# A change to a kernel

A Trainium2 kernel in raw Bass. Each change is traced through the code before it is run; then its result is given, and at the end why.

## The inputs

From the reference program:

~~~python
kernel_name = 'mk_prb_d2_jaxref_r8_9b33fd'
~~~

The reference program's inputs, by name, type and shape:

~~~text
L0_attn_x: float32 [16, 256, 128]
L0_attn_proj_mat: float32 [8, 128]
L0_attn_wq: float32 [128, 128]
L0_attn_bq: float32 [128]
L0_attn_wk: float32 [128, 128]
L0_attn_bk: float32 [128]
L0_attn_wv: float32 [128, 128]
L0_attn_bv: float32 [128]
L0_attn_wo: float32 [128, 128]
L0_attn_bo: float32 [128]
L0_attn_ln1_g: float32 [128]
L0_attn_ln1_b: float32 [128]
L0_attn_w1: float32 [128, 512]
L0_attn_b1: float32 [512]
L0_attn_w2: float32 [512, 128]
L0_attn_b2: float32 [128]
L0_attn_ln2_g: float32 [128]
L0_attn_ln2_b: float32 [128]
L0_ffn_Wqkv: float32 [6, 128, 3072]
L0_ffn_q_scale: float32 [6, 64]
L0_ffn_k_scale: float32 [6, 64]
L0_ffn_Wo: float32 [6, 1024, 128]
L0_ffn_ln_g: float32 [6, 128]
L0_ffn_ln_b: float32 [6, 128]
L0_ffn_W1: float32 [6, 128, 682]
L0_ffn_b1: float32 [6, 682]
L0_ffn_W2: float32 [6, 341, 128]
L0_ffn_b2: float32 [6, 128]
L1_attn_attention_mask: int32 [8, 512]
L1_attn_Wq: float32 [128, 128]
L1_attn_bq: float32 [128]
L1_attn_Wk: float32 [128, 128]
L1_attn_bk: float32 [128]
L1_attn_Wv: float32 [128, 128]
L1_attn_bv: float32 [128]
L1_attn_Wd: float32 [128, 128]
L1_attn_bd: float32 [128]
L1_attn_gamma: float32 [128]
L1_attn_beta: float32 [128]
L1_ffn_W_gate: float32 [128, 8]
L1_ffn_W_in: float32 [8, 128, 512]
L1_ffn_b_in: float32 [8, 512]
L1_ffn_W_out: float32 [8, 512, 128]
L1_ffn_b_out: float32 [8, 128]
~~~

## The kernel

This version passes the check below. Parts that the changes do not touch are left out, as marked.

~~~python
from contextlib import ExitStack
import numpy as np
import concourse.bass as bass
from concourse import mybir
F32 = mybir.dt.float32
F32R = mybir.dt.float32r
BF16 = mybir.dt.bfloat16
I32 = mybir.dt.int32
ALU = mybir.AluOpType
ACT = mybir.ActivationFunctionType
AX = mybir.AxisListType.X
B, N, D = 16, 256, 128
P = 128
DEPTH, HEADS, DH, WIN = 6, 16, 64, 32
INNER = HEADS * DH
# ... lines 16 to 18 left out
NW = N // WIN
QKVW = 3 * INNER
SCL = QKVW
RAWW = QKVW + 4 * DH
# ... lines 23 to 40 left out
        self.live = not isinstance(self.n, int) or 0 <= self.n < NTURN
# ... lines 42 to 45 left out
        self.n, self.live = self.m.n * 4 + self.k, self.m.live
def layers_phase(nc, layer_qk, layer_w, consts, XF):
    ctx = ExitStack()
    with ctx:
# ... lines 50 to 56 left out
        ROT = sb("rotary", [P, 2, 2, 2, DH])
        CS = sb("rotary_scaled", [P, 2, 2, 2, DH])
        XHI = [sb(f"x_shifted_hi{i}", [P, N], F32R) for i in range(2)]
        XLO = [sb(f"x_shifted_lo{i}", [P, N], F32R) for i in range(2)]
# ... lines 61 to 63 left out
        QT = sb("q_t", [P, NC_, N])
# ... lines 65 to 67 left out
        VT = sb("v_tokens", [P, 2, 2, NC_, DH])
        V2 = sb("v_by_window", [P, NW, 2, NC_, DH])
        O = sb("attn_out", [P, 512])
        OT = sb("attn_out_t", [P, NC_, N])
# ... lines 72 to 75 left out
        ZS, ZC, XN = sb("y_shifted", [P, N]), sb("y_centered", [P, N]), sb("y_normed", [P, N])
        DG = sb("rstd_diag", [P, 2, P])
        ZQ = DG
        GG = sb("gate", [P, HCH, N])
        NMX = sb("neg_max", [P, 8], F32R)
        SM, RS = sb("row_sum", [P, 8]), sb("row_rsum", [P, 8])
# ... lines 82 to 89 left out
        TP, S, A, X = ps("ps_qk_t"), ps("ps_scores"), ps("ps_attention"), ps("ps_tail")
        W1B = (PJ[1][:, 0:512], PJ[1][:, 512:1024], X[:])
# ... lines 92 to 100 left out
        wo_half, wo_mm, resid1, zs_built, mean_mm, centered, z_sq, var_mm = (sem(x) for x in (
            "wo_half", "wo_mm", "resid1", "zs_built", "mean_mm", "centered", "z_sq", "var_mm"))
# ... lines 103 to 107 left out
        QK_PIECES = ((0, 0, 0), (0, 1, 1), (1, 0, 0), (1, 1, 1))
# ... lines 109 to 120 left out
        def _(sp):
# ... lines 122 to 133 left out
            def tile0(m):
# ... lines 135 to 138 left out
                for h in range(2):
                    k = DH * h
                    sp.dma_start(V2[k + WIN:k + DH, 0, h], VT[0:WIN, 0, h]).then_inc(v2_in, 16)
                    for w in range(1, 4):
                        sp.dma_start(V2[k:k + DH, w, h], VT[WIN * (w - 1):WIN * (w + 1), 0, h]).then_inc(v2_in, 16)
            def tile1(m):
# ... lines 145 to 148 left out
                for h in range(2):
                    k = DH * h
                    sp.dma_start(V2[k + WIN:k + DH, 4, h], VT[0:WIN, 1, h]).then_inc(v2_in, 16)
                    sp.dma_start(V2[k:k + WIN, 4, h], V2[k + WIN:k + DH, 3, h]).then_inc(v2_in, 16)
                    for w in range(1, 4):
                        sp.dma_start(V2[k:k + DH, 4 + w, h], VT[WIN * (w - 1):WIN * (w + 1), 1, h]).then_inc(v2_in, 16)
# ... lines 155 to 173 left out
        def _(pe):
# ... lines 175 to 230 left out
            def score(g):
                if not g.live:
                    return
                base = TILE0 - WIN if g.t == 0 else HALO
                after(pe, exped, g.n)
                mm(S[:].rearrange("p (c k) -> p c k", k=P), IDR[:], MASKR[:, g.t:g.t + 1, :].broadcast_to([P, 4, P]), start=True, stop=False,
                   skip_group_check=True)
                pe.wait_ge(qt_out, g.n + 1)
                pe.wait_ge(kt_out, g.n * 2 + 2)
                if g.t == 1:
                    pe.wait_ge(halo, g.m.n * 2 + g.half + 1)
                for c in range(4):
                    for w in range(4):
                        q, k = g.t * P + WIN * w, base + WIN * w
                        last = mm(S[WIN * w:WIN * w + WIN, c * P:(c + 1) * P], QT[:, 4 * g.half + c, q:q + WIN],
                                  KD[:, :, 4 * g.half + c, k:k + 2 * WIN], start=False, stop=True, skip_group_check=True)
                last.then_inc(scores, 1)
            def shift(g):
                if g.live:
                    pe.wait_ge(nmax, g.n + 1)
                    mm(S[:].rearrange("p (a e) -> p a e", e=DH), IDR[:], NMX[:].unsqueeze(2).broadcast_to((P, 8, DH)), start=False, stop=True,
                       skip_group_check=True).then_inc(shifted, 1)
            def probs_t(g):
                if g.live:
                    pe.wait_ge(exped, g.n + 1)
                    after(pe, ot_out, g.n)
                    for c in range(4):
                        last = nc.tensor.transpose(A[:, c * P:(c + 1) * P], E[:, g.k % 2, c * P:(c + 1) * P], IDENT[:])
                    last.then_inc(pt_mm, 1)
            def pv(g):
                if not g.live:
                    return
                pe.wait_ge(pt_out, g.n + 1)
                pe.wait_ge(v2_in, g.m.n * V2DMA + (V2TILE0 if g.t == 0 else V2DMA))
                for c in range(4):
                    for w in range(4):
                        o = c * P
                        last = mm(A[WIN * w:WIN * w + WIN, o:o + P], PT[:, o + WIN * w:o + WIN * w + WIN],
                                  V2[:, 4 * g.t + w, :, 4 * g.half + c, :], start=True, stop=True)
                last.then_inc(pv_mm, 1)
            def out_t(g):
                if g.live:
                    pe.wait_ge(o_norm, g.n + 1)
                    for c in range(4):
                        last = nc.tensor.transpose(A[:, c * P:(c + 1) * P], O[:, c * P:(c + 1) * P], IDENT[:])
                    last.then_inc(ot_mm, 1)
            def wo_first(m):
                if m.live:
                    pe.wait_ge(ot_out, m.n * 4 + 4)
                    pe.wait_ge(resid2, m.n + (B - 1))
                    for c in range(4):
                        last = mm(X[:, 0:N], W[:, O_WO + c * P:O_WO + (c + 1) * P], OT[:, c, :], start=(c == 0), stop=False)
                    last.then_inc(wo_half, 1)
            def wo_second(m):
                if m.live:
                    for c in range(4, NC_):
                        last = mm(X[:, 0:N], W[:, O_WO + c * P:O_WO + (c + 1) * P], OT[:, c, :], start=False, stop=(c == NC_ - 1))
                    last.then_inc(wo_mm, 1)
# ... lines 289 to 295 stand in the diff
                    pe.wait_ge(z_sq, m.n + 1)
                    for t in range(2):
                        last = mm(X[:, 2 * t:2 * t + 2], ZQ[:, t, :], MEAN[:, 0:2], start=True, stop=True)
                    last.then_inc(var_mm, 1)
            def rstd_rows(m, projected):
                if m.live:
                    pe.wait_ge(diag, m.n + 1)
                    if projected.live:
                        pe.wait_ge(resid1, projected.n + 1)
                    mm(X[:, 0:N], MEAN[:], DG[:].rearrange("p a b -> p (a b)"), start=True, stop=True).then_inc(bc_mm, 1)
            def hidden(m, j):
                for r in range(2):
                    k = r * HCH + j
                    last = mm(W1B[j][:, r * N:(r + 1) * N], W[:, O_W1 + k * P:O_W1 + (k + 1) * P], XN[:], start=True, stop=True)
                last.then_inc(w1_mm, 1)
            def hidden01(m, front):
                if m.live:
                    pe.wait_ge(affine, m.n + 1)
                    pe.wait_ge(rot, front.n * 8 + 4 if front.live else NTURN * 8)
                    hidden(m, 0)
                    hidden(m, 1)
            def hidden2(m, varied):
                if m.live:
                    if varied.live:
                        pe.wait_ge(arg_ln, varied.n + 1)
                    hidden(m, 2)
            def mix(m):
                if m.live:
                    pe.wait_ge(hid, m.n * HCH + HCH)
                    for j in range(HCH):
                        last = mm(X[:, 0:N], W[:, O_W2 + j * P:O_W2 + (j + 1) * P], GG[:, j, :], start=(j == 0), stop=(j == HCH - 1))
                    last.then_inc(w2_mm, 1)
            def first():
                q0(Batch(0, 0))
            def turn(layer, j):
                now, n1, n2 = Batch(layer, j), Batch(layer, j + 1), Batch(layer, j + 2)
                w, e, h = Batch(layer, j - 1), Batch(layer, j - 2), Batch(layer, j - 3)
                gt, gs, ga = ([Group(layer, j, s - d) for s in range(4)] for d in (1, 2, 3))
                score(gs[0])
                probs_t(ga[0])
                q_t(gt[0])
                if j == B - 1 and more(layer):
                    pe.wait_ge(split, layer * 6 + 10)
                k0(n1)
# ... lines 340 to 348 stand in the diff
                q1(n1)
                mean(e)
                shift(gs[1])
                pv(ga[1])
                k_t(gt[1])
                out_t(ga[1])
                if j == 3 and (not isinstance(layer, int) or layer > 0):
                    pe.wait_ge(w_in, layer * 16 + 16)
                hidden01(h, n1)
                variance(e)
                score(gs[2])
                probs_t(ga[2])
                q_t(gt[2])
                hidden2(h, e)
                shift(gs[2])
                pv(ga[2])
                k_t(gt[2])
                k1(n1, h)
                mix(h)
                out_t(ga[2])
                if j == B - 1 and more(layer):
                    pe.wait_ge(split, layer * 6 + 12)
                v0(n1)
                score(gs[3])
                probs_t(ga[3])
                q_t(gt[3])
                if j == B + 1 and more(layer):
                    pe.wait_ge(wo_in, layer * 16 + 32)
                wo_first(w)
                shift(gs[3])
                pv(ga[3])
                k_t(gt[3])
                if j == B - 2 and more(layer):
                    pe.wait_ge(split, layer * 6 + 8)
                q0(n2)
                out_t(ga[3])
                wo_second(w)
            pe.wait_ge(const_in, 48)
            pe.wait_ge(setup, NSETUP)
            pe.wait_ge(wo_in, 16)
            pe.wait_ge(w_in, 16)
            pe.wait_ge(split, 6)
            turns(pe, first, turn)
        @block.scalar
        def _(act):
            a = nc.scalar.activation
            def high_part(m):
                if m.live:
                    after(act, proj_v, m.n * 2 - 2)
                    act.wait_ge(resid2, m.n + 1)
                    a(XHI[m.p][0:64, :], XF[0:64, m.b, :], ACT.Copy).then_inc(x_hi, 1)
                    a(XHI[m.p][64:P, 1:N], XF[64:P, m.b, 0:N - 1], ACT.Copy).then_inc(x_hi, 1)
            def square(m, i):
                if m.live:
                    act.wait_ge(proj_qk, m.n * 4 + i + 1)
                    after(act, sumsq, m.n * 4 + i)
                    a(SQ[:], PJ[i % 2][:], ACT.Square).then_inc(squared, 1)
# ... lines 406 to 411 left out
            def k_t_out(g):
                if not g.live:
                    return
                base = TILE0 if g.t == 0 else TILE1
                act.wait_ge(tk_mm, g.n + 1)
                after(act, scores, g.n - 3)
                if g.t == 0:
                    after(act, halo, g.m.n * 2 - 1 + g.half)
                for h in range(2):
                    r = slice(DH * h, DH * h + DH)
                    a(KD[r, h, 4 * g.half:4 * g.half + 4, base:base + P], TP[r, :].rearrange("p (c k) -> p c k", k=P),
                      ACT.Copy).then_inc(kt_out, 1)
            def halo_copy(m, half):
                if m.live:
                    act.wait_ge(kt_out, m.n * 8 + 2 * half + 2)
                    after(act, scores, m.n * 4 - 1 + half)
                    a(KD[:, :, 4 * half:4 * half + 4, HALO:HALO + WIN], KD[:, :, 4 * half:4 * half + 4, HALO - WIN:HALO],
                      ACT.Copy).then_inc(halo, 1)
            def exps(g):
                if g.live:
                    act.wait_ge(shifted, g.n + 1)
                    after(act, pt_mm, g.n - 1)
                    after(act, esum, g.n - 1)
                    a(E[:, g.k % 2, :], S[:], ACT.Exp, scale=8.0).then_inc(exped, 1)
            def probs_t_out(g):
                if g.live:
                    act.wait_ge(pt_mm, g.n + 1)
                    after(act, pv_mm, g.n)
                    a(PT[:], A[:], ACT.Copy).then_inc(pt_out, 1)
            def out_t_out(g):
                if g.live:
                    act.wait_ge(ot_mm, g.n + 1)
                    after(act, wo_half if g.half == 0 else wo_mm, g.m.n)
                    a(OT[:, 4 * g.half:4 * g.half + 4, g.t * P:(g.t + 1) * P], A[:].rearrange("p (c k) -> p c k", k=P),
                      ACT.Copy).then_inc(ot_out, 1)
            def values_out(m, t):
                if m.live:
                    act.wait_ge(proj_v, m.n * 2 + t + 1)
                    after(act, v2_in, m.n * V2DMA - V2DMA + V2TILE0 if t == 0 else m.n * V2DMA)
                    a(VT[:, t].rearrange("p h c e -> p (h c e)"), PJ[0][:], ACT.Copy).then_inc(v_out, 1)
            def centered_sq(m):
                if m.live:
                    act.wait_ge(centered, m.n + 1)
                    a(ZQ[:].rearrange("p t k -> p (t k)"), ZC[:], ACT.Square).then_inc(z_sq, 1)
            def scale_bias(m):
                if m.live:
                    act.wait_ge(normed, m.n + 1)
                    a(XN[:], XN[:], ACT.Identity, scale=W[:, O_VEC + V_G:O_VEC + V_G + 1],
                      bias=W[:, O_VEC + V_B:O_VEC + V_B + 1]).then_inc(affine, 1)
            def gate(m, j):
                if m.live:
                    if j == 0:
                        after(act, w2_mm, m.n)
                    act.wait_ge(w1_mm, m.n * HCH + j + 1)
                    a(GG[:, j, :], W1B[j][:, N:2 * N], ACT.Gelu,
                      bias=W[:, O_VEC + V_B1 + HCH + j:O_VEC + V_B1 + HCH + j + 1]).then_inc(gated, 1)
            def first():
                act.sem_inc(resid2, B)
                high_part(Batch(0, 0))
                square(Batch(0, 0), 0)
            def turn(layer, j):
                now, n1, n2 = Batch(layer, j), Batch(layer, j + 1), Batch(layer, j + 2)
                e, h = Batch(layer, j - 2), Batch(layer, j - 3)
                gt, gs, ga = ([Group(layer, j, s - d) for s in range(4)] for d in (1, 2, 3))
# ... lines 476 to 483 stand in the diff
                    act.wait_ge(w_in, layer * 16 + 16)
                scale_bias(h)
# ... lines 486 to 494 stand in the diff
                probs_t_out(ga[2])
# ... lines 496 to 502 stand in the diff
                out_t_out(ga[2])
                values_out(n1, 0)
                probs_t_out(ga[3])
                q_t_out(gt[3])
                exps(gs[3])
                halo_copy(now, 1)
                k_t_out(gt[3])
                square(n2, 0)
                out_t_out(ga[3])
            act.wait_ge(setup, NSETUP)
            act.wait_ge(w_in, 16)
            turns(act, first, turn)
        @block.gpsimd
        def _(pool):
            tt = nc.gpsimd.tensor_tensor
            def low_part(m, before):
                if not m.live:
                    return
                pool.wait_ge(x_hi, m.n * 2 + 2)
                after(pool, proj_v, m.n * 2 - 2)
                after(pool, before[0], before[1])
                tt(XLO[m.p][0:64, :], XF[0:64, m.b, :], XHI[m.p][0:64, :].bitcast(F32), ALU.subtract).then_inc(x_lo, 1)
                tt(XLO[m.p][64:P, 1:N], XF[64:P, m.b, 0:N - 1], XHI[m.p][64:P, 1:N].bitcast(F32), ALU.subtract).then_inc(x_lo, 1)
                pool.wait_ge(x_lo, m.n * 2 + 2)
            def add_terms(m, i):
                if m.live:
                    u = U[m.p][:, i // 2, i % 2, :]
                    pool.wait_ge(rot, m.n * 8 + 2 * i + 2)
                    tt(u, u, TB[:], ALU.add).then_inc(added, 1)
            def scale(m, k):
                if not m.live:
                    return
                t, half = k // 2, k % 2
                pool.wait_ge(added, m.n * 4 + 2 * t + 2)
                pool.wait_ge(rn, m.n + 1)
                u = U[m.p][:, t, :, 512 * half:512 * half + 512].rearrange("p x (h e) -> p x h e", e=DH)
                r = RN[m.p][:, 0:64].rearrange("p (j h) -> p j h", h=HEADS)[:, 2 * t:2 * t + 2, 8 * half:8 * half + 8]
                tt(u, u, r.unsqueeze(3).broadcast_to((P, 2, 8, DH)), ALU.mult).then_inc(scaled, 1)
            def first():
                low_part(Batch(0, 0), (setup, 0))
            def turn(layer, j):
                now, n1, n2 = Batch(layer, j), Batch(layer, j + 1), Batch(layer, j + 2)
                scale(now, 0)
                add_terms(n1, 0)
                scale(now, 1)
                add_terms(n1, 1)
                scale(now, 2)
                add_terms(n1, 2)
                low_part(n2, (added, n1.n * 4 + 3))
                scale(now, 3)
                add_terms(n1, 3)
            nc.gpsimd.memset(V2[:], 0.0).then_inc(setup, 1)
            nc.gpsimd.memset(KD[:], 0.0).then_inc(setup, 1)
            pool.wait_ge(setup, NSETUP)
            turns(pool, first, turn)
        @block.vector
        def _(dve):
            tt, stt, ts, cp = nc.vector.tensor_tensor, nc.vector.scalar_tensor_tensor, nc.vector.tensor_scalar, nc.vector.tensor_copy
            dve.wait_ge(const_in, 48)
            cp(MASKR[:].rearrange("p a b -> p (a b)"), TB[:, 0:2 * P]).then_inc(setup, 1)
            cp(IDR[:], IDENT[:]).then_inc(setup, 1)
            nc.vector.memset(MEAN[:], 1.0 / D).then_inc(setup, 1)
            nc.vector.memset(ZS[:], 0.0).then_inc(setup, 1)
            nc.vector.memset(ARG[:], 1.0).then_inc(setup, 1)
            nc.vector.memset(TINY[:], 1e-24).then_inc(setup, 1)
            dve.wait_ge(setup, 8)
            for i in range(2):
                cp(XHI[i][64:P, 0:1], ZS[64:P, 0:1]).then_inc(setup, 1)
                cp(XLO[i][64:P, 0:1], ZS[64:P, 0:1]).then_inc(setup, 1)
            dve.wait_ge(setup, NSETUP)
            def divide(layer, x, sem, used):
                o = slice(x * INNER, (x + 1) * INNER)
                dve.wait_ge(raw_in, layer * 16 + 16)
                after(dve, sem, used)
                cp(HI[:, o], RAW[:, o]).then_inc(split, 1)
                dve.wait_ge(split, layer * 6 + 2 * x + 1)
                tt(LO[:, o], RAW[:, o], HI[:, o].bitcast(F32), ALU.subtract).then_inc(split, 1)
            def tables(layer):
                dve.wait_ge(raw_in, layer * 16 + 16)
                scl = RAW[:, SCL:SCL + 4 * DH].rearrange("p (u x) -> p u x", u=1).broadcast_to([P, 2, 4 * DH])
                tt(CS[:].rearrange("p t a b e -> p t (a b e)"), ROT[:].rearrange("p t a b e -> p t (a b e)"), scl, ALU.mult).then_inc(cs_built, 1)
                dve.wait_ge(cs_built, layer + 1)
# ... lines 585 to 600 stand in the diff
                if m.live:
                    dve.wait_ge(squared, m.n * 4 + i + 1)
                    if i == 0:
                        after(dve, arg_qk, m.n)
                    nc.vector.reduce_sum(SS[:, 16 * i:16 * i + 16], SQ[:].rearrange("p (h e) -> p h e", e=DH), AX).then_inc(sumsq, 1)
            def row_max(g):
                if g.live:
                    dve.wait_ge(scores, g.n + 1)
                    nc.vector.tensor_reduce(NMX[:], S[:].rearrange("p (a e) -> p a e", e=DH), AX, ALU.max, negate=True).then_inc(nmax, 1)
            def row_sum(g):
                if g.live:
                    dve.wait_ge(exped, g.n + 1)
                    nc.vector.reduce_sum(SM[:], E[:, g.k % 2, :].rearrange("p (a e) -> p a e", e=DH), AX).then_inc(esum, 1)
                    dve.wait_ge(esum, g.n + 1)
                    nc.vector.reciprocal(RS[:], SM[:]).then_inc(rsum, 1)
            def norm_out(g):
                if g.live:
                    dve.wait_ge(pv_mm, g.n + 1)
                    after(dve, ot_mm, g.n)
                    dve.wait_ge(rsum, g.n + 1)
                    tt(O[:].rearrange("p (a e) -> p a e", e=DH), A[:].rearrange("p (a e) -> p a e", e=DH),
                       RS[:].unsqueeze(2).broadcast_to((P, 8, DH)), ALU.mult).then_inc(o_norm, 1)
            def variance_arg(m):
                if m.live:
                    dve.wait_ge(var_mm, m.n + 1)
                    ts(ARG[:, 64:66], X[:, 0:4].rearrange("p (t u) -> p t u", u=2)[:, :, 0], 1e-5, 1.0 / (D * D), ALU.add, ALU.mult).then_inc(arg_ln, 1)
            def newton(m, e):
                if not m.live and not e.live:
                    return
                if m.live:
                    dve.wait_ge(sumsq, m.n * 4 + 4)
                    tt(ARG[:, 0:64], SS[:], TINY[:, 0:1].broadcast_to((P, 64)), ALU.max).then_inc(arg_qk, 1)
                if e.live:
                    dve.wait_ge(arg_ln, e.n + 1)
                if m.live:
                    dve.wait_ge(arg_qk, m.n + 1)
                yi = YR[:].bitcast(I32)
                for k in range(CH):
                    if k > 0:
                        dve.wait_ge(chain, m.n * CH + k)
                    if k == 0:
                        ins = ts(yi, ARG[:].bitcast(I32), 1, None, ALU.arith_shift_right)
                    elif k == 1:
                        ins = ts(yi, yi, -1.0, RSQRT_SEED, ALU.mult, ALU.add)
                    elif k % 3 == 2:
                        ins = tt(RT[:], YR[:], YR[:], ALU.mult)
                    elif k % 3 == 0:
                        ins = stt(RT[:], RT[:], -0.5, ARG[:], ALU.mult, ALU.mult)
                    elif k < CH - 1:
                        ins = stt(YR[:], RT[:], 1.5, YR[:], ALU.add, ALU.mult)
                    else:
                        after(dve, scaled, m.n * 4 - 4 if m.live else (m.n - 1) * 4 if m.n <= NTURN + 1 else NTURN * 4)
                        ins = stt(RN[m.p][:], RT[:], 1.5, YR[:], ALU.add, ALU.mult).then_inc(rn, 1)
                    if k < CH - 1:
                        ins.then_inc(chain, 1)
                    else:
                        dve.sem_inc(chain, 1)
            def rstd_diag(m, turned):
                if m.live:
                    dve.wait_ge(rn, turned.n + 1)
                    after(dve, bc_mm, m.n)
                    tt(DG[:], IDENT[:].unsqueeze(1).broadcast_to((P, 2, P)), RN[turned.p][:, 64:66].unsqueeze(2).broadcast_to((P, 2, P)),
                       ALU.mult).then_inc(diag, 1)
# ... lines 664 to 678 stand in the diff
                    dve.wait_ge(bc_mm, m.n + 1)
                    dve.wait_ge(centered, m.n + 1)
                    tt(XN[:], ZC[:], X[:, 0:N], ALU.mult).then_inc(normed, 1)
            def glu(m, j):
                if m.live:
                    dve.wait_ge(gated, m.n * HCH + j + 1)
                    stt(GG[:, j, :], W1B[j][:, 0:N], W[:, O_VEC + V_B1 + j:O_VEC + V_B1 + j + 1], GG[:, j, :],
                        ALU.add, ALU.mult).then_inc(hid, 1)
            def finish(m):
                if m.live:
                    dve.wait_ge(w2_mm, m.n + 1)
                    stt(XF[:, m.b, :], X[:, 0:N], W[:, O_VEC + V_B2:O_VEC + V_B2 + 1], XF[:, m.b, :], ALU.add, ALU.add).then_inc(resid2, 1)
# ... lines 691 to 728 stand in the diff
                newton(n1, e)
                rstd_diag(e, n1)
            tables(0)
            for x in range(3):
                divide(0, x, proj_v, 0)
            turns(dve, lambda: None, turn)
BLK = 512
NBLK = B * N // BLK
RH, RD, RM = 16, 8, 128
ROUND = 12582912.0
TWO_PI = 6.2831850
CHAIN = 11
NORM_STEPS = 15
A_WQ, A_WK, A_WV, A_WO, A_W1, A_W2 = 0, 128, 256, 384, 512, 1024
A_BV, A_VEC = 1536, 1664
(AV_BQ, AV_BK, AV_BO, AV_G1, AV_B1, AV_G2, AV_B2, AV_BH, AV_BOUT) = (0, 1, 2, 3, 4, 5, 6, 7, 11)
AW = A_VEC + 12
def layer_norm(nc, S, tag):
    class LN:
        pass
    ln = LN()
    mean, cent, sq, var, arg, chain, out = (S(f"{tag}_{x}") for x in ("mean", "cent", "sq", "var", "arg", "chain", "out"))
    ln.out, ln.cent = out, cent
    tt, stt, ts = nc.vector.tensor_tensor, nc.vector.scalar_tensor_tensor, nc.vector.tensor_scalar
    def pe_mean(eng, q, src, M, bank):
        nc.tensor.matmul(bank, M[:], src, start=True, stop=True).then_inc(mean, 1)
    def pe_var(eng, q, M, ZQ, bank):
        eng.wait_ge(sq, q + 1)
        nc.tensor.matmul(bank, M[:], ZQ[:], start=True, stop=True).then_inc(var, 1)
    def act(eng, q, ZC, ZQ):
        eng.wait_ge(cent, q + 1)
        nc.scalar.activation(ZQ[:], ZC[:], ACT.Square).then_inc(sq, 1)
    def dve(eng, q, a, b, src, ZC, X2, YR, RT, bank, eps, dst, g=None, bias=None):
        yi = YR[:].bitcast(I32)
        for k in range(a, b):
            if k == 0:
                eng.wait_ge(mean, q + 1)
                tt(ZC[:], src, bank, ALU.subtract).then_inc(cent, 1)
            elif k == 1:
                eng.wait_ge(var, q + 1)
                ts(X2[:], bank, eps, None, ALU.add).then_inc(arg, 1)
            elif k < 13:
                if k == 2:
                    eng.wait_ge(arg, q + 1)
                else:
                    eng.wait_ge(chain, q * CHAIN + k - 2)
                if k == 2:
                    ins = ts(yi, X2[:].bitcast(I32), 1, None, ALU.arith_shift_right)
                elif k == 3:
                    ins = ts(yi, yi, -1.0, RSQRT_SEED, ALU.mult, ALU.add)
                elif k % 3 == 1:
                    ins = tt(RT[:], YR[:], YR[:], ALU.mult)
                elif k % 3 == 2:
                    ins = stt(RT[:], RT[:], -0.5, X2[:], ALU.mult, ALU.mult)
                else:
                    ins = stt(YR[:], RT[:], 1.5, YR[:], ALU.add, ALU.mult)
                ins.then_inc(chain, 1)
            elif k == 13:
                eng.wait_ge(chain, q * CHAIN + CHAIN)
                tt(dst, ZC[:], YR[:], ALU.mult).then_inc(out, 2 if g is None else 1)
            elif g is not None:
                eng.wait_ge(out, 2 * q + 1)
                ts(dst, dst, g, bias, ALU.mult, ALU.add).then_inc(out, 1)
    ln.pe_mean, ln.pe_var, ln.act, ln.dve = pe_mean, pe_var, act, dve
    return ln
def features_phase(nc, xT, attn_w, consts, XF, x_attn):
    ctx = ExitStack()
    with ctx:
# ... lines 797 to 806 left out
        X = sb("x", [P, BLK])
# ... lines 808 to 848 left out
        def _(sp):
# ... lines 850 to 852 left out
            sp.dma_start(X[:], xT[:, 0, :]).then_inc(x_in, 16)
            sp.dma_start(XQ[:], xT[:, 0, :]).then_inc(xq_in, 16)
            sp.wait_ge(ln.cent, 1)
            sp.dma_start(X[:], xT[:, 1, :]).then_inc(x_in, 16)
            sp.sem_inc(y_free, 1)
            with sp.Fori(1, NBLK - 1) as i:
                sp.wait_ge(ln.cent, 2 * i + 1)
                sp.dma_start(X[:], xT[:, i + 1, :]).then_inc(x_in, 16)
# ... lines 861 to 874 left out
        def _(pe):
            mm = nc.tensor.matmul
            def norm_part(p, t):
                if t == 18:
                    pe.wait_ge(x_in, 16 * p + 16)
                    ln.pe_mean(pe, 2 * p, X[:], MEAN, NORMB)
                if t == 20:
                    ln.pe_var(pe, 2 * p, MEAN, ZQ, NORMB)
                if t == 25:
                    pe.wait_ge(ln.out, 4 * p + 2)
                    ln.pe_mean(pe, 2 * p + 1, XF2(XF, p), MEAN, NORMB)
# ... lines 886 to 914 left out
            def turn(i, has_tail, has_next):
# ... lines 916 to 923 left out
                def use(t):
# ... lines 925 to 932 left out
                    else:
                        j, g = (t - 16) // 4, (t - 16) % 4
                        for s in range(2):
                            for r in range(2):
                                last = mm(AB[32 * g:32 * g + 32, s * N:(s + 1) * N], KVP[:, s, 2 * j + r, 32 * g:32 * g + 32],
                                          FT[:, t % 2, r, s * N:(s + 1) * N], start=(j == 0 and s == 0 and r == 0), stop=True,
# ... lines 939 to 1035 left out
        def _(dve):
            tt, stt, ts, cp = nc.vector.tensor_tensor, nc.vector.scalar_tensor_tensor, nc.vector.tensor_scalar, nc.vector.tensor_copy
# ... lines 1038 to 1041 left out
            ts(PBF[:], PB[:], float(1.0 / (np.sqrt(RD) * 2 * np.pi)), None, ALU.mult).then_inc(setup, 2)
# ... lines 1043 to 1048 left out
            def norm_part(p, t):
                if t in FIRST:
                    if t == 19:
                        dve.wait_ge(x_in, 16 * p + 16)
                    ln.dve(dve, 2 * p, *FIRST[t], X[:], ZC, X2, YR, RT, NORMB, 1e-5, XF2(XF, p))
                if t in SECOND:
                    if t == 26:
                        dve.wait_ge(ln.out, 4 * p + 2)
                    ln.dve(dve, 2 * p + 1, *SECOND[t], XF2(XF, p), ZC, X2, YR, RT, NORMB, 1e-5, X2N[:], vec(AV_G1), vec(AV_B1))
            def tail_part(q, t):
                if t == 2:
                    dve.wait_ge(wo_done, q + 1)
                    dve.wait_ge(y_free, q + 1)
                    stt(Y[:], G[:], vec(AV_BO), XF2(XF, q), ALU.add, ALU.add).then_inc(y_done, 1)
# ... lines 1063 to 1066 left out
                if t == 19:
                    dve.wait_ge(w2_mm, q + 1)
                    stt(Y[:], G[:], vec(AV_BOUT), Y[:], ALU.add, ALU.add).then_inc(xo, 1)
                if t == 20:
                    dve.wait_ge(xo, 2 * q + 1)
                    dve.wait_ge(xq_in, 16 * q + 16)
                    tt(Y[:], Y[:], XQ[:], ALU.add).then_inc(xo, 1)
# ... lines 1074 to 1079 left out
            def turn(i, has_tail, has_next):
                dve.wait_ge(proj, 3 * i + 3)
                for c in range(4):
                    out = bass_diag(VP, c)
                    tt(out, G[:, c * P:(c + 1) * P].rearrange("p (g j d) -> p j g d", g=4, j=4),
                       W[:, A_BV:A_BV + P].rearrange("p (g j d) -> p j g d", g=4, j=4), ALU.add).then_inc(vpad, 1)
                for t in range(NTILE):
# ... lines 1087 to 1091 left out
                    ts(RA[:, b, :].bitcast(I32), RR[:, b, :].bitcast(I32), 0x7FFFFFFF, None, ALU.bitwise_and).then_inc(fabs, 1)
# ... lines 1093 to 1097 left out
def XF2(XF, i):
    return XF[:].rearrange("p (i s) t -> p i (s t)", s=2)[:, i, :]
# ... lines 1100 to 1110 left out
def experts_phase(nc, x_attn, attn_w, gate_w, w_in, b_in, w_out, b_out, consts, XF, out):
    ctx = ExitStack()
    with ctx:
# ... lines 1114 to 1129 left out
        XN = sb("x_normed", [P, BLK])
# ... lines 1131 to 1201 left out
        def _(pe):
# ... lines 1203 to 1205 left out
            def attention(i, t):
# ... lines 1207 to 1231 left out
                if t == 17:
                    pe.wait_ge(kv_heads, i + 1)
                    for s in range(2):
                        mm(NUM[:, s * N:(s + 1) * N], NUMW[:, s, :], Q[:, s * N:(s + 1) * N], start=True, stop=True)
                        last = mm(DEN[:, s * N:(s + 1) * N], DENW[:, s, :], Q[:, s * N:(s + 1) * N], start=True, stop=True)
# ... lines 1237 to 1321 left out
        def _(dve):
            tt, stt, ts, cp = nc.vector.tensor_tensor, nc.vector.scalar_tensor_tensor, nc.vector.tensor_scalar, nc.vector.tensor_copy
# ... lines 1324 to 1333 left out
            def row(o):
                return W[:, o:o + P].rearrange("p (u d) -> p u d", u=1).broadcast_to([P, NT, P])
# ... lines 1336 to 1340 left out
            def attention(i, t):
# ... lines 1342 to 1348 left out
                if t == 0:
                    dve.wait_ge(x_in, 16 * i + 16)
                    tt(X1[:], XA[:], XF2(XF, i), ALU.add).then_inc(x1_done, 1)
# ... lines 1352 to 1359 left out
                if t == 10:
                    dve.wait_ge(q_mm, i + 1)
                    ts(QM[:], G[:], vec(CV_BQ), 0.0, ALU.add, ALU.min).then_inc(q_min, 1)
                    step(ts(Q[:], G[:], vec(CV_BQ), 0.0, ALU.add, ALU.max))
                    dve.wait_ge(k_mm, i + 1)
                    step(tt(tokens(KR), tokens(KB), row(C_BK), ALU.add))
                if t == 11:
                    chained()
                    ts(KM[:], KR[:], 0.0, None, ALU.min).then_inc(k_min, 1)
                    dve.wait_ge(gate_mm, i + 1)
                    step(cp(GL[:].rearrange("p c e -> p (c e)"), KV[:, 384:384 + NT * E_]))
                if t == 12:
                    chained()
                    dve.wait_ge(v_mm, i + 1)
                    step(tt(VE[:, :, 0:P], tokens(VB), row(C_BV), ALU.add))
# ... lines 1375 to 1377 left out
                    tt(GD[:].rearrange("p (c u) -> p c u", u=1), TOPV[:, :, 1:2], TOPV[:, :, 0:1], ALU.subtract).then_inc(gate_diff, 1)
                    for c in range(NT):
                        step(nc.vector.max_index(out=TOPI[:, c, :], in_max=TOPV[:, c, :], in_values=GL[:, c, :]))
                if t == 14:
                    dve.wait_ge(q_exp, i + 1)
                    tt(Q[:], Q[:], QE[:], ALU.add).then_inc(q_done, 1)
                    dve.wait_ge(k_exp, i + 1)
                    dve.wait_ge(q_done, i + 1)
                    stt(KE[:], KR[:], 0.0, KM[:], ALU.max, ALU.add).then_inc(kv_in, 1)
                    chained()
                    step(cp(TOPF[:], TOPI[:]))
                if t == 16:
                    dve.wait_ge(kv_mm, i + 1)
                    step(ts(KS[:], KV[:, 0:2 * VW].rearrange("p (s w) -> p s w", s=2)[:, :, P], 1e-6, None, ALU.add))
                    for s in range(2):
                        step(tt(NUMW[:, s, :], KV[:, s * VW:s * VW + P], HEADMASK[:], ALU.mult))
                    chained()
                    step(ts(DENW[:, 0, :], HEADMASK[:], KS[:, 0:1], None, ALU.mult))
                    step(ts(DENW[:, 1, :], HEADMASK[:], KS[:, 1:2], None, ALU.mult))
# ... lines 1397 to 1399 left out
                    step(ts(GW[:, 0, :], GE[:], 1.0, None, ALU.add))
# ... lines 1401 to 1403 left out
                    step(tt(GW[:, 1, :], GW[:, 0, :], GE[:], ALU.mult))
                if t == 17:
                    chained()
                    for c in range(NT):
                        step(ts(CA[:, c, :], IOTA[:], TOPF[:, c, 0:1], GW[:, 0, c:c + 1], ALU.is_equal, ALU.mult))
                        step(ts(CB[:, c, :], IOTA[:], TOPF[:, c, 1:2], GW[:, 1, c:c + 1], ALU.is_equal, ALU.mult))
                    chained()
                    tt(CA[:], CA[:], CB[:], ALU.add).then_inc(comb, 1)
                if t == 18:
# ... lines 1413 to 1416 left out
                    tt(CTX[:], NUM[:], RD_[:], ALU.mult).then_inc(ctx_done, 1)
                if t == 20:
                    dve.wait_ge(wd_mm, i + 1)
                    stt(HS[:], G[:], vec(CV_BD), XN[:], ALU.add, ALU.add).then_inc(res, 1)
# ... lines 1421 to 1431 left out
                if t == 30:
                    dve.wait_ge(ln.out, 4 * i + 4)
                    tt(AT[:], AT[:], X1[:], ALU.add).then_inc(r_done, 1)
                    assert k[0] == CSTEPS, k[0]
            def turn(i, has_next):
                after(dve, y_acc, SLOTS * i)
                dve.wait_ge(x_hi, i + 1)
                tt(XLO[:], XN[:], XHI[:].bitcast(F32), ALU.subtract).then_inc(x_lo, 1)
# ... lines 1440 to 1445 left out
                def add(e, c):
# ... lines 1447 to 1450 left out
                    stt(Y[:, c, :], YB[e % 2][:, c * P:(c + 1) * P], CE[:, c, e:e + 1], Y[:, c, :], ALU.mult, ALU.add).then_inc(y_acc, 1)
                for t in range(SLOTS):
                    e, m = t // HM, t % HM
                    if e > 1:
                        add(e - 2, m)
                    if has_next:
                        attention(i + 1, t)
                for e in (E_ - 2, E_ - 1):
                    for c in range(NT):
                        add(e, c)
                dve.wait_ge(y_acc, SLOTS * (i + 1))
            def split_w_in():
# ... lines 1463 to 1465 left out
                tt(WILO[:], WI[:], WIHI[:].bitcast(F32), ALU.subtract).then_inc(wi_split, 1)
            blocks(dve, attention, turn, split_w_in)
HD1 = D // HEADS
def constant_tables():
    half = np.arange(0, DH, 2, dtype=np.float32)
    inv_freq = (np.float32(1) / np.power(np.float32(10000), half / np.float32(DH))).astype(np.float32)
    t = np.arange(N, dtype=np.float32)
    freqs = np.tile(t[:, None] * inv_freq[None, :], (1, 2))
    base = ((half + np.float32(0.4 * DH)) / np.float32(1.4 * DH)).astype(np.float32)
    scale = np.tile(np.power(base[None, :], ((t - N // 2) / np.float32(WIN // 2))[:, None]).astype(np.float32), (1, 2))
    cos, sin = np.cos(freqs).astype(np.float32), np.sin(freqs).astype(np.float32)
    sign = np.where(np.arange(DH) < DH // 2, -1, 1).astype(np.float32)
    rotary = np.zeros((N, 2, 2, DH), np.float32)
    for s, k in enumerate((scale, (np.float32(1) / scale).astype(np.float32))):
        rotary[:, s, 0] = cos * k
        rotary[:, s, 1] = sin * sign * k
    rotary = rotary.reshape(2, P, 4 * DH).transpose(1, 0, 2).reshape(P, 8 * DH)
# ... lines 1483 to 1488 left out
    return dict(rotary=rotary, mask=np.repeat(window_mask[:, :, None], 2, 2).reshape(P, 4 * DH), ident=np.eye(P, dtype=np.float32),
                head_mask=np.kron(np.eye(HEADS), np.ones((HD1, HD1))).astype(np.float32),
                iota=np.tile(np.arange(E_, dtype=np.float32), (P, 1)))
def swap_halves(a):
    return a.reshape(*a.shape[:-1], -1, 2, DH // 2)[..., ::-1, :].reshape(a.shape)
def layers_layout(Wqkv, q_scale, k_scale, Wo, ln_g, ln_b, W1, b1, W2, b2):
# ... lines 1495 to 1498 left out
    qkv[:DEPTH, :, 2 * INNER:SCL] = v.reshape(DEPTH, P, NC_, 2, DH).transpose(0, 1, 3, 2, 4).reshape(DEPTH, P, INNER)
    for i, w in enumerate((q_scale, swap_halves(q_scale), k_scale, swap_halves(k_scale))):
        qkv[:DEPTH, :, SCL + i * DH:SCL + (i + 1) * DH] = w[:, None, :]
# ... lines 1502 to 1534 left out
def projection_layout(proj):
    out = np.zeros((P, 4, 4, RM), np.float32)
    for h in range(HEADS):
        out[HD1 * h:HD1 * (h + 1), h % 4, h // 4] = proj
    return out.reshape(P, HEADS * RM)
def kernel(**inputs):
# ... lines 1541 to 1559 left out
    out = nc.dram_tensor("out_0_dram", (B, N, D), F32, kind="ExternalOutput").ap()
# ... lines 1561 to 1563 left out
def build(nc, aps, out):
    x_attn = nc.dram_tensor("x_attn", (P, NBLK, BLK), F32, kind="Internal").ap()
    out_tokens = out.rearrange("b t d -> (b t) d").rearrange("(i c p) d -> p i c d", c=NT, p=P)
    with nc.sbuf_tensor("stream", [P, B, N], F32) as XF:
        features_phase(nc, aps["x"], aps["features_w"], aps, XF, x_attn)
        layers_phase(nc, aps["layer_qk"], aps["layer_w"], aps, XF)
        experts_phase(nc, x_attn, aps["mixing_w"], aps["gate_w"], aps["expert_in"], aps["expert_b_in"],
                      aps["expert_out"], aps["expert_b_out"], aps, XF, out_tokens)
~~~

## The check

Each version is built for the chip and then run in the instruction-level simulator with its race detector on. The run must end, and the outputs must be finite and agree with the reference within bounds. A version can fail by a data race, a semaphore race, a deadlock, NaN or inf, wrong values, a read of memory that it has not written, or a refusal by the build. The simulator fills memory that was never written with NaN and refuses most reads of bytes that still belong to an earlier tile. The race detector takes semaphore waits and drains, with what follows from them, as order. Queue order serves between TensorE's matmuls and transposes, except in the row-tile case below; on another engine it does not order a compute instruction's write after an earlier compute instruction's read, whatever the distance. It also counts as data races, when nothing orders them, two engines on one PSUM bank and 32-partition quadrant, reads included; two matmuls from different row tiles of one tiling mode into one bank and quadrant; and two Pool instructions in which different Q7 cores both read or both write the same 16 partitions, the cores being counted from each operand's start partition. A wait on an engine's compute instruction covers its earlier compute instructions. Most reads of SBUF or PSUM bytes last written under another tensor's name are refused, padding included.

## Change 1, to the kernel above

~~~diff
--- before.py
+++ after.py
@@ -289,7 +289,7 @@
             def mean(m):
                 if m.live:
                     after(pe, normed, m.n)
-                    pe.wait_ge(zs_built, m.n * 3 + 3)
+                    pe.wait_ge(zs_built, m.n * 2 + 2)
                     mm(X[:, 0:N], MEAN[:], ZS[:], start=True, stop=True).then_inc(mean_mm, 1)
             def variance(m):
                 if m.live:
@@ -340,9 +340,9 @@
                 shift(gs[0])
                 pv(ga[0])
                 k_t(gt[0])
-                rstd_rows(h, e)
                 out_t(ga[0])
                 v1(now, n1)
+                rstd_rows(h, e)
                 score(gs[1])
                 probs_t(ga[1])
                 q_t(gt[1])
@@ -476,8 +476,8 @@
                 probs_t_out(ga[0])
                 q_t_out(gt[0])
                 exps(gs[0])
+                k_t_out(gt[0])
                 square(n1, 1)
-                k_t_out(gt[0])
                 out_t_out(ga[0])
                 values_out(now, 1)
                 if j == 3 and (not isinstance(layer, int) or layer > 0):
@@ -486,9 +486,10 @@
                 probs_t_out(ga[1])
                 q_t_out(gt[1])
                 exps(gs[1])
-                square(n1, 2)
                 centered_sq(e)
                 k_t_out(gt[1])
+                high_part(n2)
+                square(n1, 2)
                 out_t_out(ga[1])
                 gate(h, 0)
                 gate(h, 1)
@@ -496,7 +497,6 @@
                 q_t_out(gt[2])
                 gate(h, 2)
                 exps(gs[2])
-                high_part(n2)
                 k_t_out(gt[2])
                 halo_copy(now, 0)
                 square(n1, 3)
@@ -585,16 +585,20 @@
             def swapped(b):
                 a = PJ[b][:, DH // 2:DH // 2 + 1]
                 return bass.AP(tensor=a.tensor, offset=a.offset, ap=[list(a.ap[0]), [DH, HEADS], [-(DH // 2), 2], [1, DH // 2]])
-            def rotate(m, i):
+            def cosines(m, i):
                 if not m.live:
                     return
                 t, x, b = QK_PIECES[i]
                 dve.wait_ge(squared, m.n * 4 + i + 1)
                 after(dve, tk_mm if x else tq_mm, m.n * 4 - 6 + 2 * t)
                 cos = CS[:, t, x, 0, :].unsqueeze(1).broadcast_to((P, HEADS, DH))
-                sin = CS[:, t, x, 1, :].rearrange("p (a b) -> p a b", a=2).unsqueeze(1).broadcast_to((P, HEADS, 2, DH // 2))
                 tt(U[m.p][:, t, x, :].rearrange("p (h e) -> p h e", e=DH), PJ[b][:].rearrange("p (h e) -> p h e", e=DH), cos,
                    ALU.mult).then_inc(rot, 1)
+            def sines(m, i):
+                if not m.live:
+                    return
+                t, x, b = QK_PIECES[i]
+                sin = CS[:, t, x, 1, :].rearrange("p (a b) -> p a b", a=2).unsqueeze(1).broadcast_to((P, HEADS, 2, DH // 2))
                 after(dve, added, m.n * 4 + i)
                 tt(TB[:].rearrange("p (h a b) -> p h a b", a=2, b=DH // 2), swapped(b), sin, ALU.mult).then_inc(rot, 1)
             def sum_squares(m, i):
@@ -664,15 +668,14 @@
             def add_residual(m):
                 if m.live:
                     dve.wait_ge(wo_mm, m.n + 1)
+                    tt(ZS[0:64, :], XF[0:64, m.b, :], X[0:64, 0:N], ALU.add).then_inc(zs_built, 1)
+                    tt(ZS[64:P, 1:N], XF[64:P, m.b, 0:N - 1], X[64:P, 0:N - 1], ALU.add).then_inc(zs_built, 1)
+                    dve.wait_ge(zs_built, m.n * 2 + 2)
                     tt(XF[:, m.b, :], XF[:, m.b, :], X[:, 0:N], ALU.add).then_inc(resid1, 1)
-                    dve.wait_ge(resid1, m.n + 1)
-                    ts(ZS[0:64, :], XF[0:64, m.b, :], 0.0, None, ALU.add).then_inc(zs_built, 1)
-                    ts(ZS[64:P, 1:N], XF[64:P, m.b, 0:N - 1], 0.0, None, ALU.add).then_inc(zs_built, 1)
-                    nc.vector.memset(ZS[64:P, 0:1], 0.0).then_inc(zs_built, 1)
             def center(m):
                 if m.live:
                     dve.wait_ge(mean_mm, m.n + 1)
-                    dve.wait_ge(zs_built, m.n * 3 + 3)
+                    dve.wait_ge(zs_built, m.n * 2 + 2)
                     tt(ZC[:], ZS[:], X[:, 0:N], ALU.subtract).then_inc(centered, 1)
             def normalize(m):
                 if m.live:
@@ -691,38 +694,42 @@
             def turn(layer, j):
                 n1, w, e, h = Batch(layer, j + 1), Batch(layer, j - 1), Batch(layer, j - 2), Batch(layer, j - 3)
                 gs, ga = ([Group(layer, j, s - d) for s in range(4)] for d in (2, 3))
+                cosines(n1, 0)
                 row_max(gs[0])
+                row_sum(ga[0])
+                sines(n1, 0)
+                norm_out(ga[0])
                 add_residual(e)
-                row_sum(ga[0])
                 sum_squares(n1, 0)
-                rotate(n1, 0)
-                norm_out(ga[0])
+                cosines(n1, 1)
                 normalize(h)
                 row_max(gs[1])
                 row_sum(ga[1])
+                sines(n1, 1)
                 center(e)
+                norm_out(ga[1])
                 sum_squares(n1, 1)
-                rotate(n1, 1)
-                norm_out(ga[1])
                 variance_arg(e)
                 if j == B - 1 and more(layer):
                     divide(layer + 1, 2, proj_v, layer * B * 2 + 2 * B)
                 if j == B - 2 and more(layer):
                     divide(layer + 1, 0, proj_qk, layer * B * 4 + 4 * B - 1)
+                cosines(n1, 2)
                 row_max(gs[2])
                 glu(h, 0)
                 glu(h, 1)
                 row_sum(ga[2])
+                sines(n1, 2)
+                norm_out(ga[2])
+                glu(h, 2)
                 sum_squares(n1, 2)
-                glu(h, 2)
-                rotate(n1, 2)
-                norm_out(ga[2])
+                cosines(n1, 3)
                 row_max(gs[3])
                 finish(h)
                 row_sum(ga[3])
+                sines(n1, 3)
+                norm_out(ga[3])
                 sum_squares(n1, 3)
-                rotate(n1, 3)
-                norm_out(ga[3])
                 if j == B - 2 and more(layer):
                     divide(layer + 1, 1, proj_qk, layer * B * 4 + 4 * B)
                     tables(layer + 1)
~~~

### Trace

1. The hunks, in order.
 - PE `mean`: wait becomes `zs_built, m.n * 2 + 2`; touches ZS and PSUM X.
 - PE turn: `rstd_rows(h, e)` moves behind `out_t(ga[0])` and `v1`; DG, X, `diag`, `resid1`, `bc_mm`.
 - ACT turn: `k_t_out(gt[0])` goes ahead of `square(n1, 1)`; `centered_sq(e)`, `k_t_out(gt[1])` and `high_part(n2)` go ahead of `square(n1, 2)`; TP, KD, SQ, ZQ, XHI.
 - DVE: `rotate` is split into `cosines` and `sines`; U, TB, PJ, `rot`.
 - DVE `add_residual`: ZS is formed from XF + X, then XF is updated; the memset of ZS[64:P, 0:1] is gone; `zs_built` counts 2 per batch.
 - DVE `center`: wait 2m+2.
 - DVE turn: cosines lead each quarter, `sum_squares` moves behind sines and `norm_out`, and `add_residual` behind `norm_out(ga[0])`.

2. Count of `zs_built`. Batch 0 gives 2, batch 5 gives 12, batch 95 gives 192. The three waits (mean, center, add_residual) all use 2n+2. No printed line still uses 3.

3. Who writes ZS[64:P, 0:1]? `nc.vector.memset(ZS[:], 0.0)` in setup covers all of ZS, and later writes touch rows 0-63 and ZS[64:P, 1:N] only. The column stays 0. The setup waits order it. Closed.

4. Values and operands. The old ZS was the rounded XF + X plus 0.0; the new one is the same fp32 sum, shifted one column for rows 64-127. Each add has one SBUF and one PSUM tensor, starting at equal partitions (0 or 64). The Trainium skill allows one PSUM tensor input to a VectorE instruction and fp32 reads. `dve.wait_ge(zs_built, m.n * 2 + 2)` puts the in-place XF write after both XF reads.

5. Does writing ZS race with `center` of the previous batch, a DVE read? Between `center(e)` in one turn and `add_residual` in the next lies `newton`, with self waits on `chain`. It runs if n1 or e is live. At the last one, batch 95 in turn 97, `newton` of turn 96 has e = 94 live, so its waits run. The PE's read of ZS is covered by `mean_mm`, on which center waited. Closed.

6. Does `mean(e)` overwrite X while the third add still reads it? The old `zs_built` came after `resid1`; now it comes before. Normally PE first runs `rstd_rows(h, e)`, which waits `resid1, projected.n + 1`. In turn j=2 of layer 0, h.n = -1 is dead and that wait is skipped, while e.n = 0 is live. `mean` itself then waits only for zs_built >= 2.
 Another path must be found. PE issues `probs_t(ga[1])` before mean. There ga[1].n = 6, so `after(pe, ot_out, g.n)` asks for 6, which is `out_t_out(ga[0])`, group 5. On ACT that stands behind `square(n1, 1)`, n1 = 3, with `after(act, sumsq, 13)`. The 13th `sumsq` is DVE `sum_squares(n1, 0)`, issued after the `resid1` add; a wait on it covers that add. So resid1 add -> sumsq 13 -> square -> ot_out 6 -> mean. `after` is not printed; its use everywhere is as a wait for that count. The chain orders the access.

7. The tail for the same access: turn 97 has h = 94 and e = 95, both live, so `rstd_rows` waits resid1 96. Middle turns are the same. All three reads of X are covered, as resid1 is the last of them.

8. `rot` counts. DVE order is cos0, sin0, cos1, sin1, cos2, sin2, cos3, sin3, two increments per piece. Pool's `m.n * 8 + 2 * i + 2` and PE's `front.n * 8 + 4` still mean complete pieces. `sines` reads PJ[b] after `cosines`, which waited for `squared`, so ACT's square of that bank is over. A refill of PJ before sines would have to ignore rot; those waits in k0, v1 are left out, but the count they can see is unchanged. TB is protected by `added, m.n * 4 + i`.

9. U reuse: cosines waits 4n-6+2t. For turn j with n = j+1 this is 4j-2 for t=0, reached in the previous turn, and 4j for t=1, reached by `gt[0]` of this turn. PE reaches both without anything later on DVE.

10. Deadlock, first quarter. cosines(n1,0) needs square(n1,0), issued at the end of the previous ACT turn. `row_max(gs[0])` frees shift, exps and pv. `norm_out(ga[0])` needs pv(ga[0]), which precedes rstd_rows. `add_residual(e)` needs wo_second of the previous turn. `sum_squares(n1,0)` frees square(n1,1); that needs k0(n1), early on PE. cosines(n1,1) follows. PE's rstd_rows needs resid1, whose predecessors need only earlier PE work: out_t(ga[0]) waits o_norm, ahead of add_residual. No cycle.

11. Second quarter. center(e) needs mean(e), ahead of shift(gs[1]) and behind q1(n1). norm_out(ga[1]) then needs pv(ga[1]), fed by probs_t_out(ga[1]), ahead of exps(gs[1]). centered_sq(e) needs center; k_t_out(gt[1]) needs k_t, behind pv. square(n1,2) needs q1 and sumsq(n1,1), which comes behind norm_out(ga[1]); none needs the ACT work behind it. out_t_out(ga[1]), gates and hidden01 follow.

12. Third and fourth quarters. cosines(n1,2) waits square(n1,2), before the gates on ACT. glu(h,2) waits gate(h,2), ahead of exps(gs[2]). cosines(n1,3) waits square(n1,3), thus k1(n1,h), behind k_t(gt[2]) and ahead of mix; all glus are already done. finish(h) waits mix, ahead of score(gs[3]) on PE, while row_max(gs[3]) precedes finish. mix needs nothing later than glu(h,2), and out_t(ga[2]) needs the earlier norm_out(ga[2]). square(n2,0) needs sum_squares(n1,3), behind norm_out(ga[3]), which needs pv(ga[3]); PE reaches it before q0(n2). No cycle.

13. `high_part(n2)` earlier: proj_v >= 2j+2 is v1(now), early on PE, and it covers all projections of `now` from XHI[p] and, through them, Pool's low_part reads. `resid2` >= n2+1 is a batch finished about thirteen turns before. No race or stall.

14. ZQ is DG. `centered_sq(e)` overwrites it after `centered`, hence after mean_mm, hence after rstd_rows(h), which still precedes mean on PE. ZC: normalize(h) is followed by waits on `mean_mm`, whose mean waited `normed, m.n`. Closed.

15. Same-engine DVE reuse: SM and RS are kept by waits on `rsum` and `esum`; O by `ot_mm`; SS by `arg_qk`; SQ by ACT's `sumsq` wait. CS rewritten by `tables(layer + 1)` after sines(n1,3): `divide` between them waits on its own `split`, covering the sines read. Closed.

16. Weighing: every suspicion traced is ordered. The riskiest new access is mean(0) writing X against the resid1 add in turn 2; `after(pe, ot_out, g.n)` in probs_t, through `after(act, sumsq, m.n * 4 + i)`, closes it. What remains is the left-out waits in q0, k0, v1. The forecast is that the version passes.

Verdict before the run: it passes the check (chance of passing: 88 in 100).

### Result

The version passed the check. It also gave the right result on a Trainium2 chip.

## Why change 1 passed

A near version failed with a data race:

~~~text
RaceCondition: Single-core race (core 0)
WRITE(stream) without proper synchronization with prior op READ(stream) which is DVE instruction #1041, but this WRITE is only synchronized with DVE instructions through #1038.
Prior Instruction I-21681 : DVE TensorTensor wait:S[wo_mm]>=1 out=[dt.float32@y_shifted_set:[[256, 64], [1, 256]]] in=[dt.float32@stream_set:[[4096, 64], [1, 256]], dt.float32@ps_tail_set:[[512, 64], [1, 256]]] op=AluOpType.add  update:S[zs_built]++1
[cut]
~~~

From that version to this one:

~~~diff
--- before.py
+++ after.py
@@ -341,7 +341,7 @@
                 pv(ga[0])
                 k_t(gt[0])
-                rstd_rows(h, e)
                 out_t(ga[0])
                 v1(now, n1)
+                rstd_rows(h, e)
                 score(gs[1])
                 probs_t(ga[1])
@@ -671,4 +671,5 @@
                     tt(ZS[0:64, :], XF[0:64, m.b, :], X[0:64, 0:N], ALU.add).then_inc(zs_built, 1)
                     tt(ZS[64:P, 1:N], XF[64:P, m.b, 0:N - 1], X[64:P, 0:N - 1], ALU.add).then_inc(zs_built, 1)
+                    dve.wait_ge(zs_built, m.n * 2 + 2)
                     tt(XF[:, m.b, :], XF[:, m.b, :], X[:, 0:N], ALU.add).then_inc(resid1, 1)
             def center(m):
@@ -701,6 +702,6 @@
                 add_residual(e)
                 sum_squares(n1, 0)
+                cosines(n1, 1)
                 normalize(h)
-                cosines(n1, 1)
                 row_max(gs[1])
                 row_sum(ga[1])
~~~

The likeliest break is inside `add_residual`. Two VectorE adds read `XF[0:64, m.b, :]` and `XF[64:P, m.b, 0:N - 1]` into ZS. The third, `tt(XF[:, m.b, :], XF[:, m.b, :], X[:, 0:N], ALU.add)`, overwrites those bytes in place. The check states the deciding rule: queue order outside TensorE does not order a write after an earlier read. Before the change, the only stream reads feeding ZS came after the XF write, behind `dve.wait_ge(resid1, m.n + 1)`. Building ZS first reverses that into a write after reads.

`dve.wait_ge(zs_built, m.n * 2 + 2)` closes it. Each batch gives two increments, so batch 0 waits for 2, and both reads have completed.

The near version lacked this line. Its message names the read: a VectorE add with `wait:S[wo_mm]>=1`, output `y_shifted`, inputs `stream` and `ps_tail`, 64 partitions, `zs_built` incremented. That is batch 0's first ZS add, #1041. The later write to `stream` was synchronized with DVE only through #1038, so no wait covered the read. The write's own instruction is cut from the message; it is likely the third add. The passing simulator run shows the race gone, and the separate chip run gave the right result. What the near version does on a chip is not run.

The trace in hindsight. Step 4 decided it: it put the in-place XF write behind both reads by the `zs_built` wait.

Step 13 is false in one number: "a batch finished about thirteen turns before". `resid2 >= n2+1` with the initial increment of B = 16 needs batch j-14. `finish(h)` handles it in turn j-11, so eleven turns before; the conclusion stands.

Step 16 names the `mean(0)` access as riskiest. The recount there holds (`ot_out` 6, `sumsq` 13), but the near run failed at the write that step 4 closed.

Steps 8 and 16 rest on left-out waits in `q0`, `k0` and `v1`, and step 6 on the unprinted helper `after`. The pass settles those doubts for the simulator's check.

To carry over. When a change makes VectorE read a buffer just before overwriting it in place, look for a wait or an explicit drain before the write that covers every read; a wait on the readers' own semaphore, with its count matching every read, is one such wait. Queue order does not supply that order in this check.
